# A change to a kernel

A Trainium2 kernel in raw Bass. Each change is traced through the code before it is run; then its result is given, and at the end why.

## The inputs

The reference program's inputs, by name, type and shape:

~~~text
x: float32 [2, 256, 512]
ctx_4096: float32 [2, 512, 512]
L0_attn_Wq: float32 [512, 4096]
L0_attn_bq: float32 [4096]
L0_attn_Wk: float32 [512, 4096]
L0_attn_bk: float32 [4096]
L0_attn_Wv: float32 [512, 4096]
L0_attn_bv: float32 [4096]
L0_attn_Wo: float32 [4096, 512]
L0_attn_bo: float32 [512]
L0_attn_gq: float32 [4096]
L0_attn_gk: float32 [4096]
L0_xattn_x1_scale: float32 [1]
L0_xattn_x1_zp: float32 [1]
L0_xattn_x2_scale: float32 [1]
L0_xattn_x2_zp: float32 [1]
L0_ffn_base_W: float32 [512, 512]
L0_ffn_base_b: float32 [512]
L0_ffn_router_W: float32 [15, 512]
L0_ffn_router_b: float32 [15]
L0_ffn_A: float32 [8, 16, 512]
L0_ffn_B: float32 [8, 512, 16]
L0_ffn_expert_map: int32 [15]
~~~

## The kernel

This version passes the check below. Parts that the changes do not touch are left out, as marked.

~~~python
from contextlib import ExitStack
import concourse.bass as bass
from concourse import mybir
F32 = mybir.dt.float32
F32R = mybir.dt.float32r
BF16 = mybir.dt.bfloat16
I32 = mybir.dt.int32
ALU = mybir.AluOpType
ACT = mybir.ActivationFunctionType
AX = mybir.AxisListType
P = 128
B, S, D = 2, 256, 512
T = B * S
NT = T // P
NC = D // P
SKV = 512
NH, DH = 32, 128
NP = NH // 2
NS = 2 * NH
PW = 2 * DH
INNER = NH * DH
NE, RK, NR = 8, 16, 15
RA = P + NR + 1
EPS_LN, EPS_RMS = 1e-5, 1e-6
ROUND = 12582912.0
MID = 128.0
QMIN, QMAX = 0.0, 255.0
U1 = 2 * NH
def decoder_layer(nc, x, ctx_t, wk, wq, wv, wo, bk, bq, bv, bo, gk, gq, qscal, ra_w, base_b, router_b, bm_w,
                  expert_map, out):
    st = ExitStack()
    with st:
        def sem(name):
            return st.enter_context(nc.semaphore(name))
        def bank(name, shape, dt=F32):
            return st.enter_context(nc.psum_tensor(name, shape, dt))
        base = (nc.sbuf_base + 63) // 64 * 64
        top = [base]
        def place(name, shape, dt, at=None):
            size = {F32: 4, F32R: 4, BF16: 2, I32: 4}[dt]
            for n in shape[1:]:
                size *= n
            if at is None:
                at = top[0]
                top[0] += (size + 31) // 32 * 32
            return nc.alloc_sbuf_tensor_at(name, shape, dt, offset=at), at
        def here(name, shape, dt, at=None):
            return place(name, shape, dt, at)[0]
        xnt_hi = here("xnt_hi", [P, NC, T], F32R)
        xnt_lo = here("xnt_lo", [P, NC, T], F32R)
        k_all, k_at = place("k_all", [P, NH, T], F32)
        q_all, q_at = place("q_all", [P, NH, T], F32)
        v_hi, vh_at = place("v_hi", [P, 2, NT, PW], F32R)
        v_lo, vl_at = place("v_lo", [P, 2, NT, PW], F32R)
        k_hi, kh_at = place("k_hi", [P, T], F32R)
        k_lo, kl_at = place("k_lo", [P, T], F32R)
        q_hi, qh_at = place("q_hi", [P, T], F32R)
        q_lo, ql_at = place("q_lo", [P, T], F32R)
        pt_hi = here("pt_hi", [P, 2, S], F32R)
        pt_lo = here("pt_lo", [P, 2, S], F32R)
        o_hi = here("o_hi", [P, T], F32R)
        o_lo = here("o_lo", [P, T], F32R)
        wo_hi = here("wo_hi", [P, D], F32R)
        wo_lo = here("wo_lo", [P, D], F32R)
        raw, raw_at = place("raw", [P, 4, 512], F32)
        probs = here("probs", [P, 2, 2, S], F32, raw_at + 2 * 2048)
        w_hi = here("w_hi", [P, 2, NC * PW], F32R)
        w_lo = here("w_lo", [P, 2, NC * PW], F32R)
        ident = here("ident", [P, P], F32)
        ident_b = here("ident_b", [P, P], BF16)
        bk_c = here("bk_c", [P, NH], F32)
        bq_c = here("bq_c", [P, NH], F32)
        bv_c = here("bv_c", [P, NH], F32)
        g_c = here("g_c", [P, NH], F32)
        gq_c = here("gq_c", [P, NH], F32)
        mhalf = here("mhalf", [P, NT], F32)
        ssq = here("ssq", [P, NT], F32)
        rk_t = here("rk_t", [P, NT], F32)
        rq_t = here("rq_t", [P, NT], F32)
        nmax = here("nmax", [P, 2, 2], F32)
        nbias = here("nbias", [P, 2, 2], F32)
        rsum = here("rsum", [P, 2, 2], F32)
        rinv = here("rinv", [P, 2, 2], F32)
        stats = here("stats", [P, NT, 6], F32)
        mv = here("mv", [P, NT, 2], F32)
        vare = here("vare", [P, NT], F32)
        rstd = here("rstd", [P, NT], F32)
        sc = here("sc", [P, 8], F32)
        assert top[0] <= nc.sbuf_usable_end, (top[0], nc.sbuf_usable_end)
        half = NT * PW * 4
        acc_k = here("acc_k", [P, T], F32, vh_at + half)
        acc_q = here("acc_q", [P, T], F32, vh_at + half + 2048)
        rkb = here("rkb", [P, T], F32, vl_at + half)
        diag = here("diag", [P, NT, P], F32, vl_at + half + 2048)
        square = here("square", [P, 2, T], F32, vl_at)
        ones = here("ones", [P, P], F32, ql_at)
        xin = here("xin", [P, NT, D], F32, q_at + (NH - NT) * T * 4)
        KS = T * 4
        x_res = here("x_res", [P, NT, D], F32, k_at)
        ctx_f = here("ctx_f", [P, B * NC, SKV], F32, k_at + 4 * KS)
        ctx_q = here("ctx_q", [P, B * NC, SKV], BF16, k_at + 12 * KS)
        ra_f = here("ra_f", [P, NC * RA], F32, k_at + 16 * KS)
        bm_f = here("bm_f", [P, D], F32, k_at + 18 * KS)
        bo_b = here("bo_b", [P, D], F32, k_at + 19 * KS)
        bb_b = here("bb_b", [P, D], F32, k_at + 20 * KS)
        rb_b = here("rb_b", [P, NR], F32, k_at + 21 * KS)
        em_i = here("em_i", [P, NR], I32, k_at + 21 * KS + 64)
        qs_b = here("qs_b", [P, 4], F32, k_at + 21 * KS + 128)
# ... lines 109 to 127 left out
        ra_hi = here("ra_hi", [P, NC * RA], F32R, vh_at)
        ra_lo = here("ra_lo", [P, NC * RA], F32R, vl_at)
        bm_hi = here("bm_hi", [P, D], F32R, kh_at)
        bm_lo = here("bm_lo", [P, D], F32R, kl_at)
        hwt_hi = here("hwt_hi", [P, NT, P], F32R, qh_at)
        hwt_lo = here("hwt_lo", [P, NT, P], F32R, ql_at)
        acc = [bank(f"acc{t}", [P, D]) for t in range(NT)]
        p_v = bank("p_v", [P, 2, PW])
# ... lines 136 to 150 left out
        xt_lo = sem("xt_lo")
        w_hi_done = sem("w_hi_done")
        w_lo_dve = sem("w_lo_dve")
        w_lo_pool = sem("w_lo_pool")
        proj_ready = sem("proj_ready")
        squared = sem("squared")
        summed = sem("summed")
        ssq_ready = sem("ssq_ready")
        ssq_out = sem("ssq_out")
        rms_pow = sem("rms_pow")
        diag_made = sem("diag_made")
        rkb_ready = sem("rkb_ready")
        rkb_out = sem("rkb_out")
        k_normed = sem("k_normed")
        kq_hi = sem("kq_hi")
        kq_lo = sem("kq_lo")
        scores_ready = sem("scores_ready")
# ... lines 168 to 179 left out
        v_hi_done = sem("v_hi_done")
        v_lo_done = sem("v_lo_done")
# ... lines 182 to 214 left out
        def head(a, h):
            return a[:, bass.ds(h, 1), :].rearrange("p a t -> p (a t)")
        def column(a, h):
            return a[:, bass.ds(h, 1)]
        def parts(n):
            return [w[:, n, 0:NC * DH].rearrange("p (c n) -> p c n", c=NC) for w in (w_hi, w_lo)]
        def pair_parts(n):
            return [w[:, n, :].rearrange("p (c n) -> p c n", c=NC) for w in (w_hi, w_lo)]
        block = st.enter_context(nc.Block())
        @block.sync
        def _(sp):
            for t in range(NT):
                sp.dma_start(xin[:, t, :], x[t]).then_inc(x_landed[t], 16)
            for r in range(4):
                sp.dma_start(raw[:, r, :], wk[r]).then_inc(w_landed[r], 16)
            for dst, src in ((bk_c, bk), (bq_c, bq), (bv_c, bv), (g_c, gk), (gq_c, gq)):
                sp.dma_start(dst[:], src).then_inc(const_landed, 16)
            def load_heads(w, i, before):
                for r in range(4):
                    sp.wait_ge(w_lo_dve, before + 4 * i + r - 3)
                    sp.dma_start(raw[:, r, :], w[bass.ds(4 * i + r, 1)].rearrange("a p n -> (a p) n")
                                 ).then_inc(w_landed[r], 16)
            with sp.Fori(1, NH // 4) as i:
                load_heads(wk, i, 0)
            with sp.Fori(0, NH // 4) as i:
                load_heads(wq, i, NH)
            def load_wv(pair, c, n):
                sp.dma_start(raw[:, n, :], wv[bass.ds(2 * pair + c, 1)].rearrange("a p n -> (a p) n")
                             ).then_inc(w_landed[n], 16)
            def load_wo(h):
                sp.dma_start(raw[:, 1, :], wo[bass.ds(h, 1)].rearrange("a p n -> (a p) n")
                             ).then_inc(w_landed[1], 16)
            for n in range(4):
                if n < 2:
                    sp.wait_ge(w_lo_dve, U1 - 3 + n)
                else:
                    sp.wait_ge(w_lo_pool, n - 1)
                load_wv(n // 2, n % 2, n % 2)
            def pair_loads(p):
                for j in range(4):
                    sp.wait_ge(w_lo_pool, 4 * p + j + 3)
                    if j % 2:
                        load_wo(2 * p + j // 2)
                    else:
                        load_wv(p + 2, j // 2, 0)
            with sp.Fori(0, 12) as p:
                pair_loads(p)
            sp.wait_ge(scores_ready, 2 * 22)
            sp.dma_start(qs_b[:], qscal.partition_broadcast(P)).then_inc(tail_landed[0], 16)
            sp.dma_start(ctx_f[:], ctx_t).then_inc(tail_landed[1], 16)
            sp.dma_start(ra_f[:], ra_w).then_inc(tail_landed[2], 16)
            sp.dma_start(bo_b[:], bo.partition_broadcast(P)).then_inc(tail_landed[3], 16)
            for t in range(NT):
                sp.dma_start(x_res[:, t, :], x[t]).then_inc(tail_landed[3], 16)
            sp.dma_start(bm_f[:], bm_w).then_inc(tail_landed[4], 16)
            sp.dma_start(bb_b[:], base_b.partition_broadcast(P)).then_inc(tail_landed[5], 16)
            sp.dma_start(rb_b[:], router_b.partition_broadcast(P)).then_inc(tail_landed[6], 16)
            sp.dma_start(em_i[:], expert_map.partition_broadcast(P)).then_inc(tail_landed[7], 16)
            with sp.Fori(12, NP) as p:
                pair_loads(p)
            for t in range(NT):
                sp.wait_ge(t_out, t + 1)
                sp.dma_start(out[t], xn[:, t, :]).then_inc(stored, 16)
            sp.wait_ge(stored, 16 * NT)
        def quant_product(pe, t):
            b = t // 2
# ... lines 281 to 292 left out
        def low_rank(pe, t):
# ... lines 294 to 296 left out
            hi = ra_hi[:].rearrange("p (c n) -> p c n", c=NC)
            lo = ra_lo[:].rearrange("p (c n) -> p c n", c=NC)
            tt = slice(t * P, (t + 1) * P)
            dst = acc[t][:, 0:RA]
            for c in range(NC):
                pe.matmul(dst, xnt_hi[:, c, tt], hi[:, c, :], start=(c == 0), stop=False)
                pe.matmul(dst, xnt_hi[:, c, tt], lo[:, c, :], start=False, stop=False)
                mm = pe.matmul(dst, xnt_lo[:, c, tt], hi[:, c, :], start=False, stop=(c == NC - 1))
            mm.then_inc(t_ra, 1)
        def base_out(pe, t):
            tt = slice(t * P, (t + 1) * P)
            if t == 0:
                pe.wait_ge(w_lo_pool, NS + 4)
                pe.wait_ge(t_x2, NT)
            for g in range(2):
                hi, lo = pair_parts(g)
                dst = p_flat[t][:, g * PW:(g + 1) * PW]
                for c in range(NC):
                    pe.matmul(dst, xnt_hi[:, c, tt], hi[:, c, :], start=(g == 0 and c == 0), stop=False,
                              skip_group_check=True)
                    pe.matmul(dst, xnt_hi[:, c, tt], lo[:, c, :], start=False, stop=False, skip_group_check=True)
                    pe.matmul(dst, xnt_lo[:, c, tt], hi[:, c, :], start=False, stop=False, skip_group_check=True)
        @block.tensor
        def _(pe):
            pe.wait_ge(consts_made, 1)
# ... lines 322 to 326 left out
            def project(i, r, before):
                u = before + 4 * i + r
                n = r % 2
                pe.wait_ge(w_lo_dve, u + 1)
                if not (isinstance(u, int) and u < 2):
                    pe.wait_ge(squared, u - 1)
                hi, lo = parts(n)
                for c in range(NC):
                    pe.matmul(acc[n][:], hi[:, c, :], xnt_hi[:, c, :], start=(c == 0), stop=False)
                    pe.matmul(acc[n][:], lo[:, c, :], xnt_hi[:, c, :], start=False, stop=False)
                    mm = pe.matmul(acc[n][:], hi[:, c, :], xnt_lo[:, c, :], start=False, stop=(c == NC - 1))
                mm.then_inc(proj_ready, 1)
            def sum_squares(sums, dst, n):
                pe.wait_ge(summed, n)
                for t in range(NT):
                    mm = pe.matmul(dst[:, t:t + 1], sums[:, t * P:(t + 1) * P], ones[:, 0:1],
                                   start=True, stop=True)
                mm.then_inc(ssq_ready, 1)
            pe.wait_ge(xt_lo, NT)
            for r in range(4):
                project(0, r, 0)
            with pe.Fori(1, NH // 4) as i:
                for r in range(4):
                    project(i, r, 0)
# ... lines 351 to 353 left out
            pe.wait_ge(diag_made, NT)
            pe.matmul(p_flat[1], ones[:], diag[:].rearrange("p t n -> p (t n)"), start=True, stop=True
                      ).then_inc(rkb_ready, 1)
            project(0, 2, NH)
            project(0, 3, NH)
            with pe.Fori(1, NH // 4) as i:
                for r in range(4):
                    project(i, r, NH)
            def scores(h, b):
                s = 2 * h + b
                if b == 0:
                    pe.wait_ge(kq_lo, 2 * h + 2)
                if not (isinstance(s, int) and s == 0):
                    pe.wait_ge(exp_done, 2 * s)
                kb = slice(b * S, (b + 1) * S)
                for a in range(2):
                    qa = slice(b * S + a * P, b * S + (a + 1) * P)
                    pe.matmul(p_s[:, a, :], q_hi[:, qa], k_hi[:, kb], start=True, stop=False)
                    pe.matmul(p_s[:, a, :], q_lo[:, qa], k_hi[:, kb], start=False, stop=False)
                    mm = pe.matmul(p_s[:, a, :], q_hi[:, qa], k_lo[:, kb], start=False, stop=True)
                mm.then_inc(scores_ready, 1)
            def transpose_probs(s, b):
                pe.wait_ge(p_normed, s + 1)
                for m in range(2):
                    for a in range(2):
                        mm = pe.transpose(p_t[:, m, a * P:(a + 1) * P],
                                          probs[:, b, a, m * P:(m + 1) * P], ident[:])
                mm.then_inc(pt_ready, 1)
            def v_tile(pair, t, par, split):
                if t == 0:
                    pe.wait_ge(w_lo_pool, split)
                e = 2 * pair + t // 2
                if t % 2 == 0 and not (isinstance(e, int) and e == 0):
                    pe.wait_ge(v_lo_done, e)
                hi, lo = pair_parts(par)
                tt = slice(t * P, (t + 1) * P)
                for c in range(NC):
                    pe.matmul(p_v[:, t % 2, :], xnt_hi[:, c, tt], hi[:, c, :], start=(c == 0), stop=False)
                    pe.matmul(p_v[:, t % 2, :], xnt_hi[:, c, tt], lo[:, c, :], start=False, stop=False)
                    mm = pe.matmul(p_v[:, t % 2, :], xnt_lo[:, c, tt], hi[:, c, :], start=False,
                                   stop=(c == NC - 1))
                if t % 2:
                    mm.then_inc(v_ready, 1)
            def project_out(h, b, first, last):
                if b == 0:
                    pe.wait_ge(o_lo_done, h + 1)
                    pe.wait_ge(w_lo_pool, 2 * h + 6)
                for t in (2 * b, 2 * b + 1):
                    tt = slice(t * P, (t + 1) * P)
                    pe.matmul(acc[t][:], o_hi[:, tt], wo_hi[:], start=first, stop=False, skip_group_check=True)
                    pe.matmul(acc[t][:], o_lo[:, tt], wo_hi[:], start=False, stop=False, skip_group_check=True)
                    mm = pe.matmul(acc[t][:], o_hi[:, tt], wo_lo[:], start=False, stop=last,
                                   skip_group_check=True)
                if b == 1:
                    mm.then_inc(wo_used, 1)
            def probs_v(h, hin, b, par):
                s = 2 * h + b
                pe.wait_ge(pt_lo_done, s + 1)
                for m in range(2):
                    cols = slice(hin * DH, (hin + 1) * DH)
                    vh, vl = v_hi[:, par, 2 * b + m, cols], v_lo[:, par, 2 * b + m, cols]
                    dst = p_o[:, b * S:(b + 1) * S]
                    pe.matmul(dst, vh, pt_hi[:, m, :], start=(m == 0), stop=False)
                    pe.matmul(dst, vl, pt_hi[:, m, :], start=False, stop=False)
                    mm = pe.matmul(dst, vh, pt_lo[:, m, :], start=False, stop=(m == 1))
                mm.then_inc(pv_done, 1)
            def pair(p, par, first=False, last=False):
                for j in range(4):
                    b = j % 2
                    h = 2 * p + j // 2
                    s = 2 * h + b
                    if not (last and j == 3):
                        scores(h + b, 1 - b)
                    transpose_probs(s, b)
                    if not last:
                        v_tile(p + 1, j, 1 - par, 4 if first else 4 * p + 3)
                    if not (first and j < 2):
                        project_out(h - 1, b, first=(first and j >= 2), last=False)
                    if j == 0:
                        pe.wait_ge(v_lo_done, 2 * p + 2)
                    probs_v(h, j // 2, b, par)
            pe.wait_ge(squared, U1)
            v_tile(0, 0, 0, 2)
            v_tile(0, 1, 0, 2)
            sum_squares(acc_q, p_flat[2], U1)
            scores(0, 0)
            v_tile(0, 2, 0, 2)
            v_tile(0, 3, 0, 2)
            pe.wait_ge(ssq_out, 2)
            pair(0, 0, first=True)
            with pe.Fori(0, (NP - 2) // 2) as i:
                pair(2 * i + 1, 1)
                pair(2 * i + 2, 0)
            pair(NP - 1, 1, last=True)
            project_out(NH - 1, 0, False, True)
            project_out(NH - 1, 1, False, True)
            pe.wait_ge(t_ones, 1)
            for b in range(B):
                pe.wait_ge(t_ctxq, 2 * (b + 1))
                for c in range(NC):
# ... lines 454 to 488 left out
        def _(act):
            for t in range(NT):
                act.wait_ge(xt_ready, t + 1)
                act.copy(xnt_hi[:, :, t * P:(t + 1) * P], acc[t][:].rearrange("p (c n) -> p c n", c=NC)
                         ).then_inc(xt_hi, 1)
            def weights_hi(i, r, before, landed):
                u = before + 4 * i + r
                act.wait_ge(w_landed[r], 16 * (landed + i + 1))
                if not (isinstance(u, int) and u < 2):
                    act.wait_ge(proj_ready, u - 1)
                act.copy(w_hi[:, r % 2, 0:NC * DH], raw[:, r, :]).then_inc(w_hi_done, 1)
            def take(i, r, before, dst, bias):
                u = before + 4 * i + r
                act.wait_ge(proj_ready, u + 1)
                if not (isinstance(u, int) and u < 2):
                    act.wait_ge(summed, u - 1)
                h = 4 * i + r
                act.activation(head(dst, h), acc[r % 2][:], ACT.Identity, bias=column(bias, h))
                act.activation(square[:, r % 2, :], acc[r % 2][:], ACT.Square, bias=column(bias, h)
                               ).then_inc(squared, 1)
            act.wait_ge(const_landed, 16 * 5)
            weights_hi(0, 0, 0, 0)
            for r in range(3):
                weights_hi(0, r + 1, 0, 0)
                take(0, r, 0, k_all, bk_c)
            with act.Fori(1, NH // 4) as i:
                weights_hi(i, 0, 0, 0)
                take(i - 1, 3, 0, k_all, bk_c)
                for r in range(3):
                    weights_hi(i, r + 1, 0, 0)
                    take(i, r, 0, k_all, bk_c)
            weights_hi(0, 0, NH, NH // 4)
            take(NH // 4 - 1, 3, 0, k_all, bk_c)
            for r in range(3):
                weights_hi(0, r + 1, NH, NH // 4)
                take(0, r, NH, q_all, bq_c)
            with act.Fori(1, NH // 4) as i:
                weights_hi(i, 0, NH, NH // 4)
                take(i - 1, 3, NH, q_all, bq_c)
                for r in range(3):
                    weights_hi(i, r + 1, NH, NH // 4)
                    take(i, r, NH, q_all, bq_c)
            def pair_weights_hi(n, buf, half_, landed):
                act.wait_ge(w_landed[n], 16 * (NH // 2 + landed))
                act.copy(w_hi[:, buf, half_ * 512:(half_ + 1) * 512], raw[:, n, :]).then_inc(w_hi_done, 1)
            def split_k_hi(h):
                act.copy(k_hi[:], head(k_all, h)).then_inc(kq_hi, 1)
            def split_q_hi(h):
                act.copy(q_hi[:], head(q_all, h)).then_inc(kq_hi, 1)
            def v_half_hi(pair, e, par):
                act.wait_ge(v_ready, 2 * pair + e + 1)
                act.copy(v_hi[:, par, 2 * e:2 * e + 2, :], p_v[:]).then_inc(v_hi_done, 1)
            def exps(h, b):
                s = 2 * h + b
                act.wait_ge(nb_done, s + 1)
                for a in range(2):
                    act.activation(probs[:, b, a, :], p_s[:, a, :], ACT.Exp, bias=nbias[:, b, a:a + 1],
                                   scale=rq_t[:, 2 * b + a:2 * b + a + 1], accum_out=rsum[:, b, a:a + 1]
                                   ).then_inc(exp_done, 1)
            act.wait_ge(proj_ready, U1 - 1)
            pair_weights_hi(0, 0, 0, 1)
            pair_weights_hi(1, 0, 1, 1)
            take(NH // 4 - 1, 3, NH, q_all, bq_c)
            act.wait_ge(k_normed, NH)
            split_k_hi(0)
            act.wait_ge(squared, U1)
            split_q_hi(0)
            pair_weights_hi(0, 1, 0, 2)
            v_half_hi(0, 0, 0)
            pair_weights_hi(1, 1, 1, 2)
            v_half_hi(0, 1, 0)
            exps(0, 0)
            def pair(p, par, last=False):
                for j in range(4):
                    b = j % 2
                    h = 2 * p + j // 2
                    s = 2 * h + b
                    if b == 0 and not (isinstance(h, int) and h == 0):
                        act.wait_ge(pv_done, 2 * h)
                        act.activation(o_hi[:], p_o[:], ACT.Identity, bias=column(bv_c, h - 1)
                                       ).then_inc(o_hi_done, 1)
                    if b == 0 and not (last and j == 2):
                        act.wait_ge(scores_ready, 2 * h + 2)
                        split_k_hi(h + 1)
                        split_q_hi(h + 1)
                    act.wait_ge(pt_ready, s + 1)
                    act.copy(pt_hi[:], p_t[:]).then_inc(pt_hi_done, 1)
                    if not (last and j == 3):
                        exps(h + b, 1 - b)
                    if b == 1 and not last:
                        v_half_hi(p + 1, j // 2, 1 - par)
                    if b == 1:
                        act.wait_ge(w_landed[1], 16 * (NH // 2 + 3 + 2 * p + j // 2))
                        if not (isinstance(h, int) and h == 0):
                            act.wait_ge(wo_used, h)
                        act.copy(wo_hi[:], raw[:, 1, :]).then_inc(w_hi_done, 1)
                    else:
                        pair_weights_hi(0, par, j // 2, 3 + 2 * p + j // 2)
            pair(0, 0)
            with act.Fori(0, (NP - 2) // 2) as i:
                pair(2 * i + 1, 1)
                pair(2 * i + 2, 0)
            pair(NP - 1, 1, last=True)
            act.wait_ge(pv_done, NS)
            act.activation(o_hi[:], p_o[:], ACT.Identity, bias=bv_c[:, NH - 1:NH]).then_inc(o_hi_done, 1)
            act.wait_ge(tail_landed[2], 16)
# ... lines 595 to 617 left out
        def _(pool):
            made = sem("made")
            pool.memset(ident[:], 0.0).then_inc(made, 1)
            pool.memset(mhalf[:], -0.5).then_inc(made, 1)
            pool.memset(ones[:], 1.0).then_inc(made, 1)
            pool.memset(acc_k[:], 0.0).then_inc(made, 1)
            pool.memset(acc_q[:], 0.0).then_inc(made, 1)
# ... lines 625 to 633 left out
            def add_square(i, r, before, sums):
                u = before + 4 * i + r
                pool.wait_ge(squared, u + 1)
                if not (isinstance(u, int) and u == 0):
                    pool.wait_ge(summed, u)
                pool.tensor_tensor(sums[:], sums[:], square[:, r % 2, :], ALU.add).then_inc(summed, 1)
            for r in range(4):
                add_square(0, r, 0, acc_k)
            with pool.Fori(1, NH // 4) as i:
                for r in range(4):
                    add_square(i, r, 0, acc_k)
            pool.wait_ge(ssq_out, 1)
            pool.tensor_tensor(rk_t[:], ssq[:], mhalf[:], ALU.pow).then_inc(rms_pow, 1)
            for r in range(4):
                add_square(0, r, NH, acc_q)
            with pool.Fori(1, NH // 4) as i:
                for r in range(4):
                    add_square(i, r, NH, acc_q)
            def chunk_lo(dst, hi, slot, n):
                pool.wait_ge(w_hi_done, U1 + n + 1)
                pool.tensor_tensor(dst, raw[:, slot, :], hi, ALU.subtract).then_inc(w_lo_pool, 1)
            def pair_chunk_lo(buf, half_, slot, n):
                cols = slice(half_ * 512, (half_ + 1) * 512)
                chunk_lo(w_lo[:, buf, cols], w_hi[:, buf, cols], slot, n)
            def split_kq_lo(h):
                pool.wait_ge(kq_hi, 2 * h + 1)
                pool.tensor_tensor(k_lo[:], head(k_all, h), k_hi[:], ALU.subtract).then_inc(kq_lo, 1)
                pool.wait_ge(kq_hi, 2 * h + 2)
                pool.tensor_tensor(q_lo[:], head(q_all, h), q_hi[:], ALU.subtract).then_inc(kq_lo, 1)
            pair_chunk_lo(0, 0, 0, 0)
            pair_chunk_lo(0, 1, 1, 1)
            pool.wait_ge(ssq_ready, 2)
            split_kq_lo(0)
            pool.wait_ge(ssq_out, 2)
            pool.tensor_tensor(rq_t[:], ssq[:], mhalf[:], ALU.pow).then_inc(rms_pow, 1)
            pair_chunk_lo(1, 0, 0, 2)
            pair_chunk_lo(1, 1, 1, 3)
            def pair(p, par, last=False):
                for j in range(4):
                    h = 2 * p + j // 2
                    if j % 2 == 0 and not (last and j == 2):
                        split_kq_lo(h + 1)
                    if j % 2:
                        chunk_lo(wo_lo[:], wo_hi[:], 1, 4 + 4 * p + j)
                    else:
                        pair_chunk_lo(par, j // 2, 0, 4 + 4 * p + j)
            pair(0, 0)
            with pool.Fori(0, (NP - 2) // 2) as i:
                pair(2 * i + 1, 1)
                pair(2 * i + 2, 0)
            pair(NP - 1, 1, last=True)
            pool.memset(ones_b[:], 1.0).then_inc(t_ones, 1)
            pool.wait_ge(t_hi, 1)
            pool.tensor_tensor(ra_lo[:], ra_f[:], ra_hi[:], ALU.subtract).then_inc(t_lo, 1)
            pool.wait_ge(t_hi, 2)
            pool.tensor_tensor(bm_lo[:], bm_f[:], bm_hi[:], ALU.subtract).then_inc(t_lo, 1)
            for t in range(2 * NT):
                pool.wait_ge(t_var, t + 1)
# ... lines 692 to 694 left out
        def _(dve):
            links = 0
            def link(ins):
                nonlocal links
                links += 1
                ins.then_inc(chain, 1)
                dve.wait_ge(chain, links)
            def variance(src, t, ready):
                link(dve.bn_stats(stats[:, t, :], src))
                link(dve.bn_aggr(mv[:, t, :], stats[:, t, :]))
                dve.tensor_scalar(vare[:, t:t + 1], mv[:, t, 1:2], EPS_LN, None, ALU.add).then_inc(ready, 1)
            for t in range(NT):
                dve.wait_ge(x_landed[t], 16)
                variance(xin[:, t, :], t, ln_var)
                if t >= 1:
                    dve.wait_ge(gpow, t)
                    dve.tensor_scalar(xin[:, t - 1, :], xin[:, t - 1, :], mv[:, t - 1, 0:1], rstd[:, t - 1:t],
                                      ALU.subtract, ALU.mult).then_inc(ln_done, 1)
            dve.wait_ge(gpow, NT)
            dve.tensor_scalar(xin[:, NT - 1, :], xin[:, NT - 1, :], mv[:, NT - 1, 0:1], rstd[:, NT - 1:NT],
                              ALU.subtract, ALU.mult).then_inc(ln_done, 1)
            for t in range(NT):
                dve.wait_ge(xt_hi, t + 1)
                tt = slice(t * P, (t + 1) * P)
                dve.tensor_tensor(xnt_lo[:, :, tt], acc[t][:].rearrange("p (c n) -> p c n", c=NC),
                                  xnt_hi[:, :, tt], ALU.subtract).then_inc(xt_lo, 1)
            def weights_lo(i, r, before):
                dve.wait_ge(w_hi_done, before + 4 * i + r + 1)
                n = r % 2
                dve.tensor_tensor(w_lo[:, n, 0:NC * DH], raw[:, r, :], w_hi[:, n, 0:NC * DH], ALU.subtract
                                  ).then_inc(w_lo_dve, 1)
            def norm_k(i, r):
                h = 4 * i + r
                dve.scalar_tensor_tensor(out=head(k_all, h), in0=head(k_all, h), scalar=column(g_c, h),
                                         in1=rkb[:], op0=ALU.mult, op1=ALU.mult).then_inc(k_normed, 1)
            for r in range(4):
                weights_lo(0, r, 0)
            dve.wait_ge(const_landed, 16 * 5)
            link(dve.scalar_tensor_tensor(out=g_c[:], in0=g_c[:], scalar=float(DH) ** -0.5, in1=gq_c[:],
                                          op0=ALU.mult, op1=ALU.mult))
            with dve.Fori(1, NH // 4) as i:
                for r in range(4):
                    weights_lo(i, r, 0)
            def mean_squares(src, n):
                dve.wait_ge(ssq_ready, n)
                dve.tensor_scalar(ssq[:], src[:, 0:NT], 1.0 / INNER, EPS_RMS, ALU.mult, ALU.add
                                  ).then_inc(ssq_out, 1)
# ... lines 742 to 751 left out
            for r in range(4):
                norm_k(0, r)
            with dve.Fori(1, NH // 4) as i:
                for r in range(4):
                    weights_lo(i, r, NH)
                    norm_k(i, r)
            def slot_max(h, b):
                s = 2 * h + b
                dve.wait_ge(scores_ready, s + 1)
                dve.tensor_reduce(nmax[:, b, :], p_s[:], AX.X, ALU.max, negate=True).then_inc(max_done, 1)
                dve.wait_ge(max_done, s + 1)
                dve.tensor_tensor(nbias[:, b, :], nmax[:, b, :], rq_t[:, 2 * b:2 * b + 2], ALU.mult
                                  ).then_inc(nb_done, 1)
            def slot_norm(h, b):
                s = 2 * h + b
                dve.wait_ge(exp_done, 2 * s + 2)
                dve.reciprocal(rinv[:, b, :], rsum[:, b, :]).then_inc(rinv_done, 1)
                dve.wait_ge(rinv_done, s + 1)
                dve.tensor_scalar(probs[:, b, 0, :], probs[:, b, 0, :], rinv[:, b, 0:1], None, ALU.mult)
                dve.tensor_scalar(probs[:, b, 1, :], probs[:, b, 1, :], rinv[:, b, 1:2], None, ALU.mult
                                  ).then_inc(p_normed, 1)
            def v_half_lo(pair, e, par):
                dve.wait_ge(v_hi_done, 2 * pair + e + 1)
                dve.tensor_tensor(v_lo[:, par, 2 * e:2 * e + 2, :], p_v[:], v_hi[:, par, 2 * e:2 * e + 2, :],
                                  ALU.subtract).then_inc(v_lo_done, 1)
            def out_lo(h):
                dve.wait_ge(o_hi_done, h + 1)
                dve.scalar_tensor_tensor(out=o_lo[:], in0=p_o[:], scalar=column(bv_c, h), in1=o_hi[:],
                                         op0=ALU.add, op1=ALU.subtract).then_inc(o_lo_done, 1)
            mean_squares(p_flat[2], 2)
            v_half_lo(0, 0, 0)
            dve.wait_ge(rms_pow, 2)
            slot_max(0, 0)
            v_half_lo(0, 1, 0)
            slot_norm(0, 0)
            def pair(p, par, last=False, extra=None):
                for j in range(4):
                    b = j % 2
                    h = 2 * p + j // 2
                    s = 2 * h + b
                    end = last and j == 3
                    if not end:
                        slot_max(h + b, 1 - b)
                    if b == 0 and not (isinstance(h, int) and h == 0):
                        out_lo(h - 1)
                    dve.wait_ge(pt_hi_done, s + 1)
                    dve.tensor_tensor(pt_lo[:], p_t[:], pt_hi[:], ALU.subtract).then_inc(pt_lo_done, 1)
                    if not end:
                        slot_norm(h + b, 1 - b)
                    if b == 1 and not last:
                        v_half_lo(p + 1, j // 2, 1 - par)
                    if extra:
                        extra(j)
            def quantise_ctx(j):
                a = slice(2 * j, 2 * j + 2)
                c = ctx_f[:, a, :]
                link(dve.tensor_scalar(c, c, qc[:, 1:2], qs_b[:, 3:4], ALU.mult, ALU.add))
                link(dve.tensor_scalar(c, c, QMIN, QMAX, ALU.max, ALU.min))
                dve.tensor_scalar(ctx_q[:, a, :], c, ROUND, ROUND + MID, ALU.add, ALU.subtract).then_inc(t_ctxq, 1)
            pair(0, 0)
            with dve.Fori(0, (NP - 2) // 2) as i:
                pair(2 * i + 1, 1)
                pair(2 * i + 2, 0)
            dve.wait_ge(tail_landed[0], 16)
            link(dve.reciprocal(qc[:, 0:1], qs_b[:, 0:1]))
# ... lines 817 to 821 left out
            dve.wait_ge(tail_landed[1], 16)
            pair(NP - 1, 1, last=True, extra=quantise_ctx)
            out_lo(NH - 1)
            dve.wait_ge(tail_landed[3], 16 * (NT + 1))
# ... lines 826 to 833 left out
            def normalise(t, n):
                dve.wait_ge(t_pow, n)
                dve.tensor_scalar(xn[:, t, :], x_res[:, t, :], mv[:, t, 0:1], rstd[:, t:t + 1],
                                  ALU.subtract, ALU.mult).then_inc(t_xn, 1)
            def quantise(t):
                dve.wait_ge(t_lin, t + 1)
                link(dve.tensor_scalar(xn[:, t, :], xn[:, t, :], QMIN, QMAX, ALU.max, ALU.min))
                dve.tensor_scalar(q1[:, t, :], xn[:, t, :], ROUND, ROUND + MID, ALU.add, ALU.subtract
                                  ).then_inc(t_q1, 1)
            for t in range(NT):
# ... lines 844 to 872 left out
            for t in range(NT):
                dve.wait_ge(t_x3hi, t + 1)
                tt = slice(t * P, (t + 1) * P)
                dve.tensor_tensor(xnt_lo[:, :, tt], acc[t][:].rearrange("p (c n) -> p c n", c=NC),
                                  xnt_hi[:, :, tt], ALU.subtract).then_inc(t_x3lo, 1)
            for t in range(NT):
                link(dve.tensor_tensor(x_res[:, t, :], x_res[:, t, :], bb_b[:], ALU.add))
# ... lines 880 to 906 left out
def kernel(**inputs):
# ... lines 908 to 911 left out
    def per_head(w):
        return np.ascontiguousarray(w.reshape(NC, P, NH, DH).transpose(2, 1, 0, 3)).reshape(NH, P, NC * DH)
    def per_pair(w):
        n = w.shape[1] // PW
        t = w.reshape(2, 2, P, n, PW).transpose(3, 0, 2, 1, 4)
        return np.ascontiguousarray(t).reshape(2 * n, P, 2 * PW)
    def columns(v):
        return np.ascontiguousarray(v.reshape(NH, DH).T)
# ... lines 920 to 944 left out
    args = [nc.dram_tensor(k, v.shape, mybir.dt.from_np(v.dtype), kind="ExternalInput").ap()
            for k, v in arrays.items()]
    y = nc.dram_tensor("out_y", (NT, P, D), F32, kind="ExternalOutput").ap()
# ... lines 948 to 951 left out
~~~

## The check

Each version is built for the chip and then run in the instruction-level simulator with its race detector on. The run must end, and the outputs must be finite and agree with the reference within bounds. A version can fail by a data race, a semaphore race, a deadlock, NaN or inf, wrong values, a read of memory that it has not written, or a refusal by the build. The simulator fills memory that was never written with NaN and refuses most reads of bytes that still belong to an earlier tile. The race detector takes semaphore waits and drains, with what follows from them, as order. Queue order serves between TensorE's matmuls and transposes, except in the row-tile case below; on another engine it does not order a compute instruction's write after an earlier compute instruction's read, whatever the distance. It also counts as data races, when nothing orders them, two engines on one PSUM bank and 32-partition quadrant, reads included; two matmuls from different row tiles of one tiling mode into one bank and quadrant; and two Pool instructions in which different Q7 cores both read or both write the same 16 partitions, the cores being counted from each operand's start partition. A wait on an engine's compute instruction covers its earlier compute instructions. Most reads of SBUF or PSUM bytes last written under another tensor's name are refused, padding included.

## Change 1, to the kernel above

~~~diff
--- before.py
+++ after.py
@@ -56,7 +56,7 @@
         k_lo, kl_at = place("k_lo", [P, T], F32R)
         q_hi, qh_at = place("q_hi", [P, T], F32R)
         q_lo, ql_at = place("q_lo", [P, T], F32R)
-        pt_hi = here("pt_hi", [P, 2, S], F32R)
+        pt_hi, pt_at = place("pt_hi", [P, 2, S], F32R)
         pt_lo = here("pt_lo", [P, 2, S], F32R)
         o_hi = here("o_hi", [P, T], F32R)
         o_lo = here("o_lo", [P, T], F32R)
@@ -68,6 +68,7 @@
         w_lo = here("w_lo", [P, 2, NC * PW], F32R)
         ident = here("ident", [P, P], F32)
         ident_b = here("ident_b", [P, P], BF16)
+        ones = here("ones", [P, P], F32)
         bk_c = here("bk_c", [P, NH], F32)
         bq_c = here("bq_c", [P, NH], F32)
         bv_c = here("bv_c", [P, NH], F32)
@@ -92,8 +93,7 @@
         acc_q = here("acc_q", [P, T], F32, vh_at + half + 2048)
         rkb = here("rkb", [P, T], F32, vl_at + half)
         diag = here("diag", [P, NT, P], F32, vl_at + half + 2048)
-        square = here("square", [P, 2, T], F32, vl_at)
-        ones = here("ones", [P, P], F32, ql_at)
+        square = here("square", [P, 2, T], F32, pt_at)
         xin = here("xin", [P, NT, D], F32, q_at + (NH - NT) * T * 4)
         KS = T * 4
         x_res = here("x_res", [P, NT, D], F32, k_at)
@@ -245,19 +245,20 @@
                 sp.dma_start(raw[:, 1, :], wo[bass.ds(h, 1)].rearrange("a p n -> (a p) n")
                              ).then_inc(w_landed[1], 16)
             for n in range(4):
-                if n < 2:
-                    sp.wait_ge(w_lo_dve, U1 - 3 + n)
-                else:
-                    sp.wait_ge(w_lo_pool, n - 1)
+                sp.wait_ge(w_lo_dve, U1 - 3 + n if n < 2 else U1 + n - 1)
                 load_wv(n // 2, n % 2, n % 2)
             def pair_loads(p):
                 for j in range(4):
-                    sp.wait_ge(w_lo_pool, 4 * p + j + 3)
+                    if isinstance(p, int) and j < 2:
+                        sp.wait_ge(w_lo_dve, U1 + 3 + j)
+                    else:
+                        sp.wait_ge(w_lo_pool, 4 * p + j - 1)
                     if j % 2:
                         load_wo(2 * p + j // 2)
                     else:
                         load_wv(p + 2, j // 2, 0)
-            with sp.Fori(0, 12) as p:
+            pair_loads(0)
+            with sp.Fori(1, 12) as p:
                 pair_loads(p)
             sp.wait_ge(scores_ready, 2 * 22)
             sp.dma_start(qs_b[:], qscal.partition_broadcast(P)).then_inc(tail_landed[0], 16)
@@ -306,7 +307,7 @@
         def base_out(pe, t):
             tt = slice(t * P, (t + 1) * P)
             if t == 0:
-                pe.wait_ge(w_lo_pool, NS + 4)
+                pe.wait_ge(w_lo_pool, NS)
                 pe.wait_ge(t_x2, NT)
             for g in range(2):
                 hi, lo = pair_parts(g)
@@ -379,9 +380,9 @@
                         mm = pe.transpose(p_t[:, m, a * P:(a + 1) * P],
                                           probs[:, b, a, m * P:(m + 1) * P], ident[:])
                 mm.then_inc(pt_ready, 1)
-            def v_tile(pair, t, par, split):
+            def v_tile(pair, t, par, by, split):
                 if t == 0:
-                    pe.wait_ge(w_lo_pool, split)
+                    pe.wait_ge(by, split)
                 e = 2 * pair + t // 2
                 if t % 2 == 0 and not (isinstance(e, int) and e == 0):
                     pe.wait_ge(v_lo_done, e)
@@ -397,7 +398,7 @@
             def project_out(h, b, first, last):
                 if b == 0:
                     pe.wait_ge(o_lo_done, h + 1)
-                    pe.wait_ge(w_lo_pool, 2 * h + 6)
+                    pe.wait_ge(w_lo_pool, 2 * h + 2)
                 for t in (2 * b, 2 * b + 1):
                     tt = slice(t * P, (t + 1) * P)
                     pe.matmul(acc[t][:], o_hi[:, tt], wo_hi[:], start=first, stop=False, skip_group_check=True)
@@ -426,19 +427,21 @@
                         scores(h + b, 1 - b)
                     transpose_probs(s, b)
                     if not last:
-                        v_tile(p + 1, j, 1 - par, 4 if first else 4 * p + 3)
+                        if first:
+                            v_tile(p + 1, j, 1 - par, w_lo_dve, U1 + 4)
+                        else:
+                            v_tile(p + 1, j, 1 - par, w_lo_pool, 4 * p - 1)
                     if not (first and j < 2):
                         project_out(h - 1, b, first=(first and j >= 2), last=False)
                     if j == 0:
                         pe.wait_ge(v_lo_done, 2 * p + 2)
                     probs_v(h, j // 2, b, par)
-            pe.wait_ge(squared, U1)
-            v_tile(0, 0, 0, 2)
-            v_tile(0, 1, 0, 2)
+            v_tile(0, 0, 0, w_lo_dve, U1 + 2)
+            v_tile(0, 1, 0, w_lo_dve, U1 + 2)
+            scores(0, 0)
             sum_squares(acc_q, p_flat[2], U1)
-            scores(0, 0)
-            v_tile(0, 2, 0, 2)
-            v_tile(0, 3, 0, 2)
+            v_tile(0, 2, 0, w_lo_dve, U1 + 2)
+            v_tile(0, 3, 0, w_lo_dve, U1 + 2)
             pe.wait_ge(ssq_out, 2)
             pair(0, 0, first=True)
             with pe.Fori(0, (NP - 2) // 2) as i:
@@ -507,27 +510,25 @@
                 act.activation(square[:, r % 2, :], acc[r % 2][:], ACT.Square, bias=column(bias, h)
                                ).then_inc(squared, 1)
             act.wait_ge(const_landed, 16 * 5)
-            weights_hi(0, 0, 0, 0)
-            for r in range(3):
-                weights_hi(0, r + 1, 0, 0)
-                take(0, r, 0, k_all, bk_c)
+            for r in range(2):
+                weights_hi(0, r, 0, 0)
+            for r in range(2, 4):
+                weights_hi(0, r, 0, 0)
+                take(0, r - 2, 0, k_all, bk_c)
             with act.Fori(1, NH // 4) as i:
-                weights_hi(i, 0, 0, 0)
-                take(i - 1, 3, 0, k_all, bk_c)
-                for r in range(3):
-                    weights_hi(i, r + 1, 0, 0)
-                    take(i, r, 0, k_all, bk_c)
-            weights_hi(0, 0, NH, NH // 4)
-            take(NH // 4 - 1, 3, 0, k_all, bk_c)
-            for r in range(3):
-                weights_hi(0, r + 1, NH, NH // 4)
-                take(0, r, NH, q_all, bq_c)
+                for r in range(4):
+                    weights_hi(i, r, 0, 0)
+                    take(i if r >= 2 else i - 1, (r - 2) % 4, 0, k_all, bk_c)
+            for r in range(4):
+                weights_hi(0, r, NH, NH // 4)
+                if r < 2:
+                    take(NH // 4 - 1, r + 2, 0, k_all, bk_c)
+                else:
+                    take(0, r - 2, NH, q_all, bq_c)
             with act.Fori(1, NH // 4) as i:
-                weights_hi(i, 0, NH, NH // 4)
-                take(i - 1, 3, NH, q_all, bq_c)
-                for r in range(3):
-                    weights_hi(i, r + 1, NH, NH // 4)
-                    take(i, r, NH, q_all, bq_c)
+                for r in range(4):
+                    weights_hi(i, r, NH, NH // 4)
+                    take(i if r >= 2 else i - 1, (r - 2) % 4, NH, q_all, bq_c)
             def pair_weights_hi(n, buf, half_, landed):
                 act.wait_ge(w_landed[n], 16 * (NH // 2 + landed))
                 act.copy(w_hi[:, buf, half_ * 512:(half_ + 1) * 512], raw[:, n, :]).then_inc(w_hi_done, 1)
@@ -545,14 +546,15 @@
                     act.activation(probs[:, b, a, :], p_s[:, a, :], ACT.Exp, bias=nbias[:, b, a:a + 1],
                                    scale=rq_t[:, 2 * b + a:2 * b + a + 1], accum_out=rsum[:, b, a:a + 1]
                                    ).then_inc(exp_done, 1)
+            act.wait_ge(k_normed, 1)
+            split_k_hi(0)
+            act.wait_ge(squared, NH + 1)
+            split_q_hi(0)
             act.wait_ge(proj_ready, U1 - 1)
             pair_weights_hi(0, 0, 0, 1)
             pair_weights_hi(1, 0, 1, 1)
+            take(NH // 4 - 1, 2, NH, q_all, bq_c)
             take(NH // 4 - 1, 3, NH, q_all, bq_c)
-            act.wait_ge(k_normed, NH)
-            split_k_hi(0)
-            act.wait_ge(squared, U1)
-            split_q_hi(0)
             pair_weights_hi(0, 1, 0, 2)
             v_half_hi(0, 0, 0)
             pair_weights_hi(1, 1, 1, 2)
@@ -660,14 +662,8 @@
                 pool.tensor_tensor(k_lo[:], head(k_all, h), k_hi[:], ALU.subtract).then_inc(kq_lo, 1)
                 pool.wait_ge(kq_hi, 2 * h + 2)
                 pool.tensor_tensor(q_lo[:], head(q_all, h), q_hi[:], ALU.subtract).then_inc(kq_lo, 1)
-            pair_chunk_lo(0, 0, 0, 0)
-            pair_chunk_lo(0, 1, 1, 1)
-            pool.wait_ge(ssq_ready, 2)
-            split_kq_lo(0)
             pool.wait_ge(ssq_out, 2)
             pool.tensor_tensor(rq_t[:], ssq[:], mhalf[:], ALU.pow).then_inc(rms_pow, 1)
-            pair_chunk_lo(1, 0, 0, 2)
-            pair_chunk_lo(1, 1, 1, 3)
             def pair(p, par, last=False):
                 for j in range(4):
                     h = 2 * p + j // 2
@@ -778,8 +774,20 @@
                 dve.wait_ge(o_hi_done, h + 1)
                 dve.scalar_tensor_tensor(out=o_lo[:], in0=p_o[:], scalar=column(bv_c, h), in1=o_hi[:],
                                          op0=ALU.add, op1=ALU.subtract).then_inc(o_lo_done, 1)
+            def first_pairs_lo(n):
+                dve.wait_ge(w_hi_done, U1 + n + 1)
+                cols = slice(n % 2 * 512, n % 2 * 512 + 512)
+                dve.tensor_tensor(w_lo[:, n // 2, cols], raw[:, n % 2, :], w_hi[:, n // 2, cols], ALU.subtract
+                                  ).then_inc(w_lo_dve, 1)
+            dve.wait_ge(kq_hi, 2)
+            dve.tensor_tensor(k_lo[:], k_all[:, 0, :], k_hi[:], ALU.subtract).then_inc(kq_lo, 1)
+            dve.tensor_tensor(q_lo[:], q_all[:, 0, :], q_hi[:], ALU.subtract).then_inc(kq_lo, 1)
+            first_pairs_lo(0)
+            first_pairs_lo(1)
+            first_pairs_lo(2)
+            v_half_lo(0, 0, 0)
             mean_squares(p_flat[2], 2)
-            v_half_lo(0, 0, 0)
+            first_pairs_lo(3)
             dve.wait_ge(rms_pow, 2)
             slot_max(0, 0)
             v_half_lo(0, 1, 0)
~~~

### Trace

1. The diff, hunk by hunk.
 - `pt_hi` keeps its size and its address is named `pt_at`.
 - `ones` gets its own 512 bytes, leaving `ql_at`.
 - `square` (4096 bytes) moves from `vl_at` to `pt_at`, over `pt_hi` and `pt_lo`.
 - SP: the `raw` reload waits use `w_lo_dve` for the first chunks and `w_lo_pool` less 4 after; `pair_loads(0)` is peeled.
 - PE: `base_out`, `v_tile` and `project_out` get new counts; `wait_ge(squared, U1)` goes; `scores(0, 0)` moves before `sum_squares`.
 - ACT: `take` runs two units behind `weights_hi`; the head-0 splits move up with waits `k_normed` 1 and `squared` 33.
 - Pool: four chunks and `split_kq_lo(0)` are removed, with `ssq_ready` 2.
 - DVE: it gains the head-0 splits and `first_pairs_lo(0..3)`.

2. Space. Large buffers: xnt 16384, k/q_all 131072, v 16384, k/q splits 8192, pt 4096, o 4096, wo 4096, raw 8192, w 16384, making 208896. Small ones: ident 512, ident_b 256, ones 512, five bias/gain columns 640, four [P,NT] tiles 128, four [P,2,2] tiles 128, stats 96, mv 32, vare, rstd and sc 96, making 2400. The sum is 211296. About 208 KiB = 212992 is usable, leaving 1696 less any base offset. The exact `sbuf_base` is not printed, so a small residual risk stays.

3. ACT skew, first trips. The order is wh0, wh1, wh2, take0, wh3, take1. wh2 waits `proj_ready` 1, and project 0 needs only `w_lo_dve` 1. Project 2 waits `w_lo_dve` 3 and `squared` 1, and take0 waits `proj_ready` 1. Nothing circles. In the loop, r=0 gives take(i-1,2), r=1 take(i-1,3), r=2 take(i,0), r=3 take(i,1), so each head is taken once and in order.

4. Does the K to Q switch deadlock? take 31 now follows wh33, which waits `proj_ready` 32 (project 31) and a load gated by `w_lo_dve` 30. Neither depends on the K norm. wh34 and wh35 need projects 32 and 33; the old order needed at least that much. PE lines 351-353 and DVE 742-751 are left out, but the new order demands no later PE or DVE event than the old one did before the same ACT result.

5. Buffer reuse in the skew. wh(u) rewrites `w_hi[u%2]` after project u-2, and that project waited on `w_lo_dve` u-1, so DVE's read is covered too. take(u) rewrites `square` after `summed` u-1. project(u) rewrites `acc` after `squared` u-1.

6. Last trips. After the loop the takes reach u=61. Can ACT pass `proj_ready` 63? Project 62 needs wh62 and `squared` 61, both done. `pair_weights_hi(0,0,0,1)` overwrites `w_hi[:,0]` after project 62. `w_hi[:,1]` is written after take 63, whose wait is `proj_ready` 64. Project 63 needs `squared` 62, which take 61 supplied.

7. Counts for raw. DVE makes `w_lo_dve` 65, 66, 67, 68. Loads n=0,1 wait 61 and 62 (units 60, 61 on slots 0, 1). Loads n=2,3 wait 65 and 66. `pair_loads(0)` waits 67 for slot 0, 68 for slot 1, then `w_lo_pool` 1 and 2; p=1 waits 3,4,5,6; p=15 j=3 waits 62. Each is the previous reader of that slot. The chain also includes the previous `w_landed` being consumed, so two loads never share a semaphore in flight.

8. PE counts. Pair p=1 fetches value tiles of pair 2: Pool chunks 1 and 3, and the wait is 4-1=3. `project_out(0)` waits 2, the first wo chunk. `base_out` waits 64 = 16*4. `v_tile(1, ...)` waits `w_lo_dve` 68, all four early chunks.

9. DVE head-0 splits. `k_all[:, 0, :]` was written by `norm_k` on DVE itself, and the Trainium skill's VectorE page says queue order does not make such a read safe. Is it ordered? ACT waits `k_normed` 1, raises `kq_hi`, and DVE waits `kq_hi` 2, so a semaphore path closes it. `q_all` head 0 is take 32, `squared` 33, matched by NH + 1.

10. `kq_lo` now has two producers. Could Pool's increment meet PE's wait for 2? Pool's first needs `kq_hi` 3, from ACT after `scores_ready` 2, which follows PE passing `kq_lo` 2. The increments are ordered. The same path orders Pool's rewrite of `k_lo`/`q_lo` and ACT's rewrite of `k_hi`.

11. Start-up deadlock check. PE `v_tile(0,0..1)` needs 66; DVE gives it after ACT's first two pair chunks. DVE `first_pairs_lo(2)` waits `w_hi_done` 67: SP load n=2 was released at 65 and takes 62, 63 need only PE and Pool. `v_half_lo(0,0,0)` waits `v_hi_done` 1, from `v_ready` 1, already possible. PE's `scores(0,0)` needs `kq_lo` 2, done earlier; `sum_squares` needs `summed` 64. `mean_squares` follows, then chunk 3 (68, load released at 66), then `rms_pow` 2, which Pool gives after `ssq_out` 2. PE tiles 2, 3 need `v_lo_done` 1. ACT then reaches `exps` on `nb_done` 1. All advance.

12. Waits that vanished. ACT's `k_normed` NH: `split_k_hi(1)` comes after ACT passed `nb_done` 1, and DVE issued that after every `norm_k`, so it covers them. ACT's `squared` 64: `v_ready` 2 follows PE's `summed` 64 wait. PE's `squared` 64 guarded `acc` reuse; `project_out` comes after `sum_squares`, which waits `summed` 64. Pool's `ssq_ready` 2 protected `ones` under `q_lo`; `ones` no longer lies there.

13. Overlays. `pt_hi` is first written after `pt_ready` 1, behind PE's `summed` 64, so every Pool read of `square` is over. `pt_lo` follows `pt_hi_done`. The first half of `v_lo` has no `square` now, so the early `v_half_lo` hits no live data. `rkb` and `acc_q` sit in parity 1; its writes in `pair(0)` follow `exp_done` and `sum_squares`. `probs` over slots 2, 3 is written after DVE's unit 63.

14. PSUM. The definition of `p_flat` is left out. The old order let `scores` follow `sum_squares` with no wait for `mean_squares`, while transposes waited `ssq_out` 2, so `p_flat[2]` is consistent with `p_t`, apart from `p_s`. `p_flat[1]` was read before `k_normed` 1, which `kq_lo` 2 implies.

15. Weighing. No printed line yields a fault. The riskiest new access is DVE's read of `k_all` head 0 after its own `norm_k`; `dve.wait_ge(kq_hi, 2)` closes it through ACT. What remains is the unseen lines and the thin space margin. The forecast is that this version will pass.

Verdict before the run: it passes the check (chance of passing: 88 in 100).

### Result

The version passed the check.

## Why change 1 passed

A near version failed with a data race:

~~~text
RaceCondition: Single-core race (core 0)
WRITE(v_lo_54) without proper synchronization with prior op READ(square_94) which is Pool instruction #80, but this WRITE is only synchronized with Pool instructions through #79.
Prior Instruction I-2403 :  PL TensorTensor wait:S[summed]>=R[Pool_tmp_2394] out=[dt.float32@acc_q_91_set:[[512, 128], [1, 512]]] in=[dt.float32@acc_q_91_set:[[512, 128], [1, 512]], dt.float32@square_94_set:[[1024, 128], [1, 512]]] op=AluOpType.add  update:S[summed]++1
[cut]
~~~

From that version to this one:

~~~diff
--- before.py
+++ after.py
@@ -57,5 +57,5 @@
         q_hi, qh_at = place("q_hi", [P, T], F32R)
         q_lo, ql_at = place("q_lo", [P, T], F32R)
-        pt_hi = here("pt_hi", [P, 2, S], F32R)
+        pt_hi, pt_at = place("pt_hi", [P, 2, S], F32R)
         pt_lo = here("pt_lo", [P, 2, S], F32R)
         o_hi = here("o_hi", [P, T], F32R)
@@ -94,5 +94,5 @@
         rkb = here("rkb", [P, T], F32, vl_at + half)
         diag = here("diag", [P, NT, P], F32, vl_at + half + 2048)
-        square = here("square", [P, 2, T], F32, vl_at)
+        square = here("square", [P, 2, T], F32, pt_at)
         xin = here("xin", [P, NT, D], F32, q_at + (NH - NT) * T * 4)
         KS = T * 4
~~~

The riskiest reordering puts `v_half_lo(0, 0, 0)` before `mean_squares(p_flat[2], 2)`. In the kernel before the change the opposite order held: `dve.wait_ge(ssq_ready, n)` with n = 2 covered PE's `summed` 64, so every Pool read of `square` was over.

The early write waits only for `v_hi_done` 1. Behind it ACT's take 63 has waited `summed` 62, which covers the adds of units 0 to 61. The add of unit 62 reads `square[:, 0, :]` with nothing ordering it. At `vl_at` those 2048 bytes are also `v_lo[:, 0, 0:2, :]`. This matches the near run's message: WRITE(v_lo_54) against READ(square_94), Pool instruction #80, synchronised only through #79. That the pair is unit 62 and `v_half_lo(0, 0, 0)` is likely, since the message prints no slot.

`square = here("square", [P, 2, T], F32, pt_at)` removes the overlap. Its 4096 bytes now lie over `pt_hi` and `pt_lo`. ACT writes `pt_hi` after `pt_ready` 1, which PE raises after `sum_squares(acc_q, p_flat[2], U1)` has waited `summed` 64; DVE writes `pt_lo` after `pt_hi_done` 1. The rule comes from the check: two engines' accesses to the same bytes, at least one of them a write, need an order made by semaphore waits or drains.

The trace in hindsight. The forecast was right. Step 13 decided it: it places `square` under `pt_hi` and `pt_lo`, behind `summed` 64, and notes that the early `v_half_lo` "hits no live data". Step 15 ranked the head-0 read of `k_all` as riskiest. Step 14 rested on the left-out definition of `p_flat`, and step 4 passed over left-out PE and DVE lines. Step 2 left open the base offset against 1696 spare bytes. The pass settles these doubts for the build and the simulator; a chip run is not run.

To carry over. When a write moves ahead of a wait, list the buffers that share its bytes and count how far the remaining waits cover the other engine's reads, especially the last one or two loop units. If the overlay moves instead, trace the first write of its new host in the same way.
